# A change to a kernel

A Trainium2 kernel in Tile for eight cores. Each change is traced through the code before it is run; then its result is given, and at the end why.

## The inputs

From the reference program:

~~~python
kernel_name = 'mk_adj_preln_d1_adj_r2_ddd8a1'
~~~

The reference program's inputs, by name, type and shape, before any split over the cores:

~~~text
x: bfloat16 [64, 128, 128]
adj: bfloat16 [64, 128, 128]
L0_gnn_w_se: bfloat16 [3, 128]
L0_gnn_b_se: bfloat16 [3]
L0_gnn_conv1_w: bfloat16 [128, 128, 1]
L0_gnn_bn1_g: bfloat16 [128]
L0_gnn_bn1_b: bfloat16 [128]
L0_gnn_bn1_m: bfloat16 [128]
L0_gnn_bn1_v: bfloat16 [128]
L0_gnn_conv2_w: bfloat16 [128, 128, 17]
L0_gnn_bn2_g: bfloat16 [128]
L0_gnn_bn2_b: bfloat16 [128]
L0_gnn_bn2_m: bfloat16 [128]
L0_gnn_bn2_v: bfloat16 [128]
L0_gnn_w_msg: bfloat16 [128, 128]
L0_gnn_b_msg: bfloat16 [128]
L0_gnn_w_ih: bfloat16 [384, 256]
L0_gnn_b_ih: bfloat16 [384]
L0_gnn_w_hh: bfloat16 [384, 128]
L0_gnn_b_hh: bfloat16 [384]
~~~

## The kernel

This version passes the check below.

~~~python
from contextlib import ExitStack
import concourse.bass as bass
import concourse.tile as tile
from concourse import mybir
from concourse.libnrt import PhysicalAddress
from concourse.replica_groups import get_dma_mask_from_physical, logical_to_physical_core_id
from concourse.masks import make_identity
BF = mybir.dt.bfloat16
F32 = mybir.dt.float32
AF = mybir.ActivationFunctionType
OP = mybir.AluOpType
ET = mybir.EngineType
EPS = 1e-5
NCORE = 8
G = 8
CH = 4
TAPS = [8] + [k for k in range(17) if k != 8]
def input_shard_spec():
    s = ("core_a", "core_b", "hbm")
    return {"x": (s, None, None), "adj": (s, None, None)}
def kernel(tc, ins, outs):
    nc = tc.nc
    out = outs[0]
    p = "L0_gnn_"
    V, S, P, T = nc.vector, nc.scalar, nc.gpsimd, nc.tensor
    with tc.tile_pool(name="const", bufs=1) as cp, \
         tc.tile_pool(name="work", bufs=1) as wp, \
         tc.tile_pool(name="rot", bufs=2) as rp, \
         tc.tile_pool(name="ps", bufs=8, space=bass.MemoryType.PSUM) as pp, \
         ExitStack() as es:
        def ps(name):
            return pp.tile([128, 512], F32, tag="ps", name=name)
        def psb(name):
            return pp.tile([128, 1024], BF, tag="ps", name=name)
        x_sb = wp.tile([128, CH, 2, 128], BF, name="x_sb")
        m_sb = wp.tile([128, CH, 2, 128], BF, name="m_sb")
        w2_sb = cp.tile([128, 128, 17], BF, name="w2_sb")
        w1_sb = cp.tile([128, 128], BF, name="w1_sb")
        wm_sb = cp.tile([128, 128], BF, name="wm_sb")
        wih_sb = cp.tile([128, 3, 256], BF, name="wih_sb")
        whh_sb = cp.tile([128, 3, 128], BF, name="whh_sb")
        wse_sb = cp.tile([3, 128], BF, name="wse_sb")
        prm = cp.tile([128, 14], BF, name="prm")
        bmsg = cp.tile([1, 128], BF, name="bmsg")
        bse = cp.tile([128, 3], BF, name="bse")
        def tokview(ap):
            return ap.rearrange("(c g) (p j) d -> c (g p) j d", c=CH, j=2)
        xv = ins["x"][:, :, :].rearrange("b n d -> (b n) d").rearrange("(c p j) d -> p c (j d)", c=CH, j=2)
        mv = ins["adj"][:, :, :].rearrange("b n d -> (b n) d").rearrange("(c p j) d -> p c (j d)", c=CH, j=2)
        nc.sync.dma_start(out=x_sb[:].rearrange("p c j d -> p c (j d)"), in_=xv)
        nc.scalar.dma_start(out=w1_sb[:], in_=ins[p + "conv1_w"][:, :, :].rearrange("o c k -> o (c k)"))
        col = lambda n: ins[p + n][:].rearrange("(k p) -> p k", p=128)
        for i, n in enumerate(["bn1_g", "bn1_b", "bn1_m", "bn1_v", "bn2_g", "bn2_b", "bn2_m", "bn2_v"]):
            (nc.scalar if i % 2 else nc.gpsimd).dma_start(out=prm[:, i:i + 1], in_=col(n), allow_slow_dma=True) if False else \
                (nc.scalar if i % 2 else nc.gpsimd).dma_start(out=prm[:, i:i + 1], in_=col(n))
        nc.sync.dma_start(out=w2_sb[:].rearrange("o c k -> o (c k)"), in_=ins[p + "conv2_w"][:, :, :].rearrange("o c k -> o (c k)"))
        nc.sync.dma_start(out=wse_sb[:], in_=ins[p + "w_se"][:, :])
        nc.sync.dma_start(out=wm_sb[:], in_=ins[p + "w_msg"][:, :])
        nc.sync.dma_start(out=m_sb[:].rearrange("p c j d -> p c (j d)"), in_=mv)
        nc.sync.dma_start(out=wih_sb[:], in_=ins[p + "w_ih"][:, :].rearrange("(k o) c -> o k c", o=128))
        nc.sync.dma_start(out=whh_sb[:], in_=ins[p + "w_hh"][:, :].rearrange("(k o) c -> o k c", o=128))
        nc.gpsimd.dma_start(out=bmsg[:], in_=ins[p + "b_msg"][:].rearrange("(a d) -> a d", a=1))
        nc.gpsimd.dma_start(out=bse[:], in_=ins[p + "b_se"][:].rearrange("(a d) -> a d", a=1).to_broadcast([128, 3]))
        nc.gpsimd.dma_start(out=prm[:, 8:11], in_=col("b_ih"))
        nc.gpsimd.dma_start(out=prm[:, 11:14], in_=col("b_hh"))
        ident = cp.tile([128, 128], BF, name="ident")
        half = cp.tile([128, 128], BF, name="half")
        nhalf = cp.tile([128, 128], BF, name="nhalf")
        make_identity(nc, ident[:])
        P.tensor_scalar(out=half[:], in0=ident[:], scalar1=0.5, scalar2=None, op0=OP.mult)
        P.tensor_scalar(out=nhalf[:], in0=ident[:], scalar1=-0.5, scalar2=None, op0=OP.mult)
        ones = cp.tile([1, 128], BF, name="ones")
        P.memset(ones[:], 1.0)
        epst = cp.tile([128, 1], F32, name="epst")
        P.memset(epst[:], EPS)
        lnm = cp.tile([128, G, 16], BF, name="lnm")
        rnm = cp.tile([128, G, 144], BF, name="rnm")
        P.memset(lnm[:], 0.0)
        P.memset(rnm[:], 0.0)
        P.memset(lnm[:, :, 3:5], -1.0)
        P.memset(rnm[:, :, 5:7], -1.0)
        st = wp.tile([128, CH * 2, 6], F32, name="st")
        mv2 = wp.tile([128, CH * 2, 2], F32, name="mv2")
        for c in range(CH):
            for j in range(2):
                i = c * 2 + j
                V.bn_stats(out=st[:, i, :], in_=x_sb[:, c, j, :])
                V.bn_aggr(out=mv2[:, i, :], in_=st[:, i, :])
        rstd = wp.tile([128, CH * 2], F32, name="rstd")
        S.activation(out=rstd[:], in_=mv2[:, :, 1], func=AF.Sqrt, bias=epst[:], scale=1.0)
        V.reciprocal(out=rstd[:], in_=rstd[:])
        prf = cp.tile([128, 14], F32, name="prf")
        V.tensor_copy(out=prf[:], in_=prm[:])
        bsc = cp.tile([128, 2], F32, name="bsc")
        bbi = cp.tile([128, 2], F32, name="bbi")
        bnv = prf[:, 0:8].rearrange("p (l q) -> p l q", l=2)
        S.activation(out=bsc[:], in_=bnv[:, :, 3], func=AF.Sqrt, bias=epst[:], scale=1.0)
        V.reciprocal(out=bsc[:], in_=bsc[:])
        V.tensor_tensor(out=bsc[:], in0=bsc[:], in1=bnv[:, :, 0], op=OP.mult)
        V.tensor_tensor(out=bbi[:], in0=bsc[:], in1=bnv[:, :, 2], op=OP.mult)
        V.tensor_tensor(out=bbi[:], in0=bnv[:, :, 1], in1=bbi[:], op=OP.subtract)
        hrz = cp.tile([128, 2], F32, name="hrz")
        V.tensor_tensor(out=hrz[:], in0=prf[:, 8:10], in1=prf[:, 11:13], op=OP.add)
        V.tensor_scalar(out=hrz[:], in0=hrz[:], scalar1=0.5, scalar2=None, op0=OP.mult)
        xn = wp.tile([128, CH, 2, 128], BF, name="xn")
        hT = wp.tile([128, 1024], BF, name="hT")
        for c in range(CH):
            for j in range(2):
                i = c * 2 + j
                V.tensor_scalar(out=xn[:, c, j, :], in0=x_sb[:, c, j, :], scalar1=mv2[:, i, 0:1],
                                scalar2=rstd[:, i:i + 1], op0=OP.subtract, op1=OP.mult)
        for h in range(2):
            pt = psb(f"pxT{h}")
            ptv = pt[:, 0:512].rearrange("d (c j q) -> d c j q", c=2, j=2)
            for c in range(2):
                for j in range(2):
                    T.transpose(ptv[:, c, j, :], xn[:, h * 2 + c, j, :], ident[:])
            for c in range(2):
                o = hT[:, (h * 2 + c) * 256:(h * 2 + c + 1) * 256].rearrange("d (q j) -> d q j", j=2)
                V.tensor_scalar(out=o, in0=ptv[:, c].rearrange("d j q -> d q j"), scalar1=0.0, scalar2=None, op0=OP.max)
        wt = cp.tile([128, 11, 128], BF, name="wt")
        wseT = cp.tile([128, 3], BF, name="wseT")
        srcs = [w1_sb[:], wm_sb[:]] + [wih_sb[:, k, 0:128] for k in range(3)] + \
               [wih_sb[:, k, 128:256] for k in range(3)] + [whh_sb[:, k, :] for k in range(3)]
        pw = psb("pw_a")
        T.transpose(pw[:, 0:128], srcs[0], ident[:])
        V.tensor_copy(out=wt[:, 0, :], in_=pw[:, 0:128])
        pw = psb("pw_se")
        T.transpose(pw[:, 0:3], wse_sb[:], ident[0:3, 0:3])
        V.tensor_copy(out=wseT[:], in_=pw[:, 0:3])
        w2p = cp.tile([128, 17, 128], BF, name="w2p")
        w2T = cp.tile([128, 17, 128], BF, name="w2T")
        for a, b in ((0, 6), (6, 12), (12, 17)):
            S.activation(out=w2p[:, a:b, :], in_=w2_sb[:, :, a:b].rearrange("o c k -> o k c"), func=AF.Copy, scale=bsc[:, 1:2])
        for a, b in ((0, 8), (8, 16), (16, 17)):
            pw = psb(f"pw2_{a}")
            for k in range(a, b):
                T.transpose(pw[:, (k - a) * 128:(k - a + 1) * 128], w2p[:, k, :], ident[:])
            V.tensor_copy(out=w2T[:, a:b, :].rearrange("c k o -> c (k o)"), in_=pw[:, 0:(b - a) * 128])
        pw = psb("pw_m")
        T.transpose(pw[:, 0:128], srcs[1], ident[:])
        V.tensor_copy(out=wt[:, 1, :], in_=pw[:, 0:128])
        h1 = wp.tile([128, 1024], BF, name="h1")
        for h in range(2):
            pc = ps(f"pc1_{h}")
            T.matmul(pc[:], wt[:, 0, :], hT[:, h * 512:(h + 1) * 512], start=True, stop=True)
            S.activation(out=h1[:, h * 512:(h + 1) * 512], in_=pc[:], func=AF.Relu, bias=bbi[:, 0:1], scale=bsc[:, 0:1])
        pse = ps("pse")
        psv = pse[:, 0:24].rearrange("m (g k) -> m g k", g=G)
        for g in range(G):
            T.matmul(psv[:, g, :], hT[:, g * 128:(g + 1) * 128], wseT[:], start=True, stop=True)
        sb = lnm[:, :, 0:3]
        V.tensor_tensor(out=sb, in0=psv, in1=bse[:].unsqueeze(1).to_broadcast([128, G, 3]), op=OP.add)
        V.tensor_scalar(out=rnm[:, :, 0:3], in0=sb, scalar1=2.0, scalar2=None, op0=OP.mult)
        sq = wp.tile([128, G, 3], F32, name="sq")
        sqs = wp.tile([128, G], F32, name="sqs")
        V.tensor_tensor(out=sq[:], in0=sb, in1=sb, op=OP.mult)
        V.tensor_reduce(out=sqs[:], in_=sq[:], axis=mybir.AxisListType.X, op=OP.add)
        V.tensor_copy(out=rnm[:, :, 3], in_=sqs[:])
        V.tensor_tensor(out=rnm[:, :, 4], in0=sqs[:], in1=rnm[:, :, 3], op=OP.subtract)
        V.tensor_copy(out=lnm[:, :, 5:7], in_=rnm[:, :, 3:5])
        pl = psb("pl")
        T.transpose(pl[:, 0:128], lnm[:].rearrange("m g k -> m (g k)"), ident[:])
        lT = wp.tile([128, 128], BF, name="lT")
        V.tensor_copy(out=lT[:], in_=pl[:, 0:128])
        rT = wp.tile([128, G, 128], BF, name="rT")
        pr = psb("pr")
        rflat = rnm[:].rearrange("m g k -> m (g k)")
        for g in range(G):
            T.transpose(pr[:, g * 128:(g + 1) * 128], rflat[:, g * 128:(g + 1) * 128], ident[:])
        E = wp.tile([128, G, 128], BF, name="E")
        for h in range(2):
            V.tensor_copy(out=rT[:, h * 4:(h + 1) * 4, :].rearrange("r g n -> r (g n)"), in_=pr[:, h * 512:(h + 1) * 512])
            px = ps(f"px{h}")
            T.matmul(px[:], lT[:], rT[:, h * 4:(h + 1) * 4, :].rearrange("r g n -> r (g n)"), start=True, stop=True)
            S.activation(out=E[:, h * 4:(h + 1) * 4, :].rearrange("m g n -> m (g n)"), in_=px[:], func=AF.Exp)
        msg = wp.tile([128, G, 128], BF, name="msg")
        for h in range(2):
            pm = ps(f"pm{h}")
            T.matmul(pm[:], ones[:], bmsg[:].unsqueeze(1).to_broadcast([1, 4, 128]), start=True, stop=False)
            for g in range(4):
                T.matmul(pm[:, g * 128:(g + 1) * 128], hT[:, (h * 4 + g) * 128:(h * 4 + g + 1) * 128], wt[:, 1, :], start=False, stop=(g == 3))
            S.activation(out=msg[:, h * 4:(h + 1) * 4, :].rearrange("m g d -> m (g d)"), in_=pm[:], func=AF.Relu)
        A = wp.tile([128, G, 128], BF, name="A")
        for h in range(2):
            pt = psb(f"pmT{h}")
            ptv = pt[:, 0:512].rearrange("d (c j q) -> d c j q", c=2, j=2)
            for c in range(2):
                for j in range(2):
                    T.transpose(ptv[:, c, j, :], m_sb[:, h * 2 + c, j, :], ident[:])
            for c in range(2):
                cc_ = h * 2 + c
                o = A[:, cc_ * 2:cc_ * 2 + 2, :].rearrange("m g n -> m (g n)").rearrange("m (q j) -> m q j", j=2)
                e = E[:, cc_ * 2:cc_ * 2 + 2, :].rearrange("m g n -> m (g n)").rearrange("m (q j) -> m q j", j=2)
                V.tensor_tensor(out=o, in0=ptv[:, c].rearrange("m j q -> m q j"), in1=e, op=OP.mult)
        nmpT = wp.tile([128, 1024], BF, name="nmpT")
        for h in range(2):
            pn = ps(f"pn{h}")
            for g in range(4):
                T.matmul(pn[:, g * 128:(g + 1) * 128], msg[:, h * 4 + g, :], A[:, h * 4 + g, :], start=True, stop=True)
            V.tensor_copy(out=nmpT[:, h * 512:(h + 1) * 512], in_=pn[:])
        for a, b in ((2, 8), (8, 11)):
            pw = psb(f"pwg{a}")
            for k in range(a, b):
                T.transpose(pw[:, (k - a) * 128:(k - a + 1) * 128], srcs[k], ident[:])
            V.tensor_copy(out=wt[:, a:b, :].rearrange("c k o -> c (k o)"), in_=pw[:, 0:(b - a) * 128])
        recv = wp.tile([128, CH, NCORE - 1, 256], BF, name="recv")
        ov = out[:, :, :].rearrange("b n d -> (b n) d").rearrange("(r c p j) d -> p c r (j d)", r=NCORE, c=CH, j=2)
        h1v = h1[:].rearrange("c (g n) -> c g n", g=G)
        xcT = wp.tile([128, 1024], BF, name="xcT")
        own = wp.tile([128, CH, 256], BF, name="own")
        tot = sum(mask_to0(0, r)[1] for r in range(1, NCORE))
        cc = es.enter_context(tc.collective(replica_groups=[list(range(8))], shared_outs=[recv[:]], sems=CH))
        for c in range(CH):
            t0 = c * 256
            sl = slice(t0, t0 + 256)
            pc = ps(f"pc2_{c}")
            pcv = pc[:, 0:256].rearrange("o (g n) -> o g n", g=2)
            T.matmul(pc[:, 0:256], ident[:], hT[:, sl], start=True, stop=False)
            for k in range(17):
                s = k - 8
                lo, hi = max(0, -s), min(128, 128 - s)
                T.matmul(pcv[:, :, lo:hi], w2T[:, k, :], h1v[:, c * 2:c * 2 + 2, lo + s:hi + s], start=False, stop=(k == 16))
            S.activation(out=xcT[:, sl], in_=pc[:, 0:256], func=AF.Relu, bias=bbi[:, 1:2])
            prz = ps(f"prz{c}")
            pnn = ps(f"pnn{c}")
            xs = [(2, nmpT, 5), (0, hT, 8), (1, xcT, 2)]
            for q in range(2):
                for i, (src, b) in enumerate(((hT, 8), (nmpT, 5), (xcT, 2))):
                    T.matmul(prz[:, q * 256:(q + 1) * 256], wt[:, b + q, :], src[:, sl], start=(i == 0), stop=(i == 2))
            T.matmul(pnn[:, 256:512], wt[:, 10, :], hT[:, sl], start=True, stop=True)
            r = rp.tile([128, 256], BF, name="r")
            z = rp.tile([128, 256], BF, name="z")
            S.activation(out=r[:], in_=prz[:, 0:256], func=AF.Tanh, bias=hrz[:, 0:1], scale=0.5)
            r1 = rp.tile([128, 256], BF, name="r1")
            V.tensor_scalar(out=r1[:], in0=r[:], scalar1=1.0, scalar2=None, op0=OP.add)
            rg = rp.tile([128, 256], BF, name="rg")
            V.scalar_tensor_tensor(out=rg[:], in0=pnn[:, 256:512], scalar=prf[:, 13:14], in1=r1[:], op0=OP.add, op1=OP.mult)
            S.activation(out=z[:], in_=prz[:, 256:512], func=AF.Tanh, bias=hrz[:, 1:2], scale=0.5)
            pg = ps(f"pg{c}")
            T.matmul(pg[:, 0:256], wt[:, 7, :], nmpT[:, sl], start=True, stop=False)
            T.matmul(pg[:, 0:256], wt[:, 4, :], xcT[:, sl], start=False, stop=False)
            T.matmul(pg[:, 0:256], half[:], rg[:], start=False, stop=True)
            zh = rp.tile([128, 256], BF, name="zh")
            V.scalar_tensor_tensor(out=zh[:], in0=z[:], scalar=1.0, in1=hT[:, sl], op0=OP.add, op1=OP.mult)
            n = rp.tile([128, 256], BF, name="n")
            S.activation(out=n[:], in_=pg[:, 0:256], func=AF.Tanh, bias=prf[:, 10:11])
            w = rp.tile([128, 256], BF, name="w")
            V.scalar_tensor_tensor(out=w[:], in0=z[:], scalar=1.0, in1=n[:], op0=OP.subtract, op1=OP.mult)
            po = ps(f"po{c}")
            for j in range(2):
                T.matmul(po[:, j * 128:(j + 1) * 128], zh[:].rearrange("d (q j) -> d q j", j=2)[:, :, j], half[:], start=True, stop=False)
                T.matmul(po[:, j * 128:(j + 1) * 128], w[:].rearrange("d (q j) -> d q j", j=2)[:, :, j], nhalf[:], start=False, stop=True)
            V.tensor_tensor(out=own[:, c, :], in0=po[:, 0:256], in1=x_sb[:, c, :, :].rearrange("p j d -> p (j d)"), op=OP.add)
            for arm in tc.SwitchCoreId([ET.Pool, ET.SP], n=128):
                rank = arm.logical % 8
                base = arm.logical - rank
                if rank == 0:
                    if c == 0:
                        cc.wait_entry_barrier(synchronizes=[recv[:]])
                    cc.wait_inc(cc.sems[c], tot, acquire=[recv[:, c]])
                    nc.sync.dma_start(out=ov[:, c, 0], in_=own[:, c])
                    nc.sync.dma_start(out=ov[:, c, 1:], in_=recv[:, c])
                else:
                    dst = logical_to_physical_core_id(base, arm.node_id_4)
                    pa = PhysicalAddress.from_phys(dst, node_id=arm.node_id_4)
                    assert pa.rid == arm.pa.rid
                    mask = get_dma_mask_from_physical(arm.pa.phys, dst)
                    cc.remote_dma(recv[:, c, rank - 1, :], own[:, c, :], remote_sem=cc.sems[c],
                                  pid=pa.pnc, routing_id=pa.rid, dma_engine_mask=mask)
def mask_to0(base, r):
    m = get_dma_mask_from_physical(logical_to_physical_core_id(base + r, 0), logical_to_physical_core_id(base, 0))
    return m, bin(m).count("1")
~~~

## The check

Each version is built for the chip and then run in the instruction-level simulator with its race detector on. The run must end, and the outputs must be finite and agree with the reference within bounds. A version can fail by a data race, a semaphore race, a deadlock, NaN or inf, wrong values, a read of memory that it has not written, or a refusal by the build. The simulator fills memory that was never written with NaN and refuses most reads of bytes that still belong to an earlier tile. Tile gives a tile its slot at its first write; tiles of one tag take their slots in the order in which the code first writes them, while other ready work may be reordered; a deadlock over slots is found when the kernel is built.

## Change 1, to the kernel above

~~~diff
--- before.py
+++ after.py
@@ -28,10 +28,15 @@
          tc.tile_pool(name="rot", bufs=2) as rp, \
          tc.tile_pool(name="ps", bufs=8, space=bass.MemoryType.PSUM) as pp, \
          ExitStack() as es:
-        def ps(name):
-            return pp.tile([128, 512], F32, tag="ps", name=name)
-        def psb(name):
-            return pp.tile([128, 1024], BF, tag="ps", name=name)
+        def ps(name, tag="ps", bufs=5):
+            return pp.tile([128, 512], F32, tag=tag, bufs=bufs, name=name)
+        def psb(name, tag="ps", bufs=5):
+            return pp.tile([128, 1024], BF, tag=tag, bufs=bufs, name=name)
+        wz = cp.tile([128, 512], BF, name="wz")
+        epst = cp.tile([128, 1], F32, name="epst")
+        junk = cp.tile([128, 2], F32, name="junk")
+        V.memset(epst[:], EPS)
+        V.memset(wz[:], 0.0)
         x_sb = wp.tile([128, CH, 2, 128], BF, name="x_sb")
         m_sb = wp.tile([128, CH, 2, 128], BF, name="m_sb")
         w2_sb = cp.tile([128, 128, 17], BF, name="w2_sb")
@@ -40,213 +45,299 @@
         wih_sb = cp.tile([128, 3, 256], BF, name="wih_sb")
         whh_sb = cp.tile([128, 3, 128], BF, name="whh_sb")
         wse_sb = cp.tile([3, 128], BF, name="wse_sb")
-        prm = cp.tile([128, 14], BF, name="prm")
+        bn = {q: cp.tile([128, 2], BF, name=f"bn{q}") for q in "vgmb"}
+        bih = cp.tile([128, 3], BF, name="bih")
+        bhh = cp.tile([128, 3], BF, name="bhh")
         bmsg = cp.tile([1, 128], BF, name="bmsg")
         bse = cp.tile([128, 3], BF, name="bse")
-        def tokview(ap):
-            return ap.rearrange("(c g) (p j) d -> c (g p) j d", c=CH, j=2)
+        ident = cp.tile([128, 128], BF, name="ident")
+        make_identity(nc, ident[:])
         xv = ins["x"][:, :, :].rearrange("b n d -> (b n) d").rearrange("(c p j) d -> p c (j d)", c=CH, j=2)
         mv = ins["adj"][:, :, :].rearrange("b n d -> (b n) d").rearrange("(c p j) d -> p c (j d)", c=CH, j=2)
-        nc.sync.dma_start(out=x_sb[:].rearrange("p c j d -> p c (j d)"), in_=xv)
-        nc.scalar.dma_start(out=w1_sb[:], in_=ins[p + "conv1_w"][:, :, :].rearrange("o c k -> o (c k)"))
         col = lambda n: ins[p + n][:].rearrange("(k p) -> p k", p=128)
-        for i, n in enumerate(["bn1_g", "bn1_b", "bn1_m", "bn1_v", "bn2_g", "bn2_b", "bn2_m", "bn2_v"]):
-            (nc.scalar if i % 2 else nc.gpsimd).dma_start(out=prm[:, i:i + 1], in_=col(n), allow_slow_dma=True) if False else \
-                (nc.scalar if i % 2 else nc.gpsimd).dma_start(out=prm[:, i:i + 1], in_=col(n))
+        def bnload(eng, l, q):
+            eng.dma_start(out=bn[q][:, l - 1:l], in_=col(f"bn{l}_{q}"))
+        xf = x_sb[:].rearrange("p c j d -> p c (j d)")
+        nc.sync.dma_start(out=xf[:, 0:2], in_=xv[:, 0:2])
+        bnload(nc.scalar, 1, "v")
         nc.sync.dma_start(out=w2_sb[:].rearrange("o c k -> o (c k)"), in_=ins[p + "conv2_w"][:, :, :].rearrange("o c k -> o (c k)"))
+        bnload(nc.scalar, 2, "v")
+        nc.sync.dma_start(out=xf[:, 2:4], in_=xv[:, 2:4])
+        S.activation(out=junk[:, 0:1], in_=epst[:], func=AF.Sqrt)
+        bnload(nc.scalar, 1, "g")
+        nc.sync.dma_start(out=w1_sb[:], in_=ins[p + "conv1_w"][:, :, :].rearrange("o c k -> o (c k)"))
+        bnload(nc.scalar, 2, "g")
+        for q in "mb":
+            for l in (1, 2):
+                bnload(nc.gpsimd, l, q)
+        nc.gpsimd.dma_start(out=bse[:], in_=ins[p + "b_se"][:].rearrange("(a d) -> a d", a=1).to_broadcast([128, 3]))
         nc.sync.dma_start(out=wse_sb[:], in_=ins[p + "w_se"][:, :])
+        nc.sync.dma_start(out=m_sb[:].rearrange("p c j d -> p c (j d)"), in_=mv)
         nc.sync.dma_start(out=wm_sb[:], in_=ins[p + "w_msg"][:, :])
-        nc.sync.dma_start(out=m_sb[:].rearrange("p c j d -> p c (j d)"), in_=mv)
         nc.sync.dma_start(out=wih_sb[:], in_=ins[p + "w_ih"][:, :].rearrange("(k o) c -> o k c", o=128))
         nc.sync.dma_start(out=whh_sb[:], in_=ins[p + "w_hh"][:, :].rearrange("(k o) c -> o k c", o=128))
-        nc.gpsimd.dma_start(out=bmsg[:], in_=ins[p + "b_msg"][:].rearrange("(a d) -> a d", a=1))
-        nc.gpsimd.dma_start(out=bse[:], in_=ins[p + "b_se"][:].rearrange("(a d) -> a d", a=1).to_broadcast([128, 3]))
-        nc.gpsimd.dma_start(out=prm[:, 8:11], in_=col("b_ih"))
-        nc.gpsimd.dma_start(out=prm[:, 11:14], in_=col("b_hh"))
-        ident = cp.tile([128, 128], BF, name="ident")
+        nc.sync.dma_start(out=bmsg[:], in_=ins[p + "b_msg"][:].rearrange("(a d) -> a d", a=1))
+        nc.sync.dma_start(out=bih[:], in_=col("b_ih"))
+        nc.sync.dma_start(out=bhh[:], in_=col("b_hh"))
+        es.enter_context(tc.manual_schedule(engines={ET.PE, ET.Activation, ET.DVE}))
         half = cp.tile([128, 128], BF, name="half")
         nhalf = cp.tile([128, 128], BF, name="nhalf")
-        make_identity(nc, ident[:])
-        P.tensor_scalar(out=half[:], in0=ident[:], scalar1=0.5, scalar2=None, op0=OP.mult)
-        P.tensor_scalar(out=nhalf[:], in0=ident[:], scalar1=-0.5, scalar2=None, op0=OP.mult)
         ones = cp.tile([1, 128], BF, name="ones")
-        P.memset(ones[:], 1.0)
-        epst = cp.tile([128, 1], F32, name="epst")
-        P.memset(epst[:], EPS)
         lnm = cp.tile([128, G, 16], BF, name="lnm")
         rnm = cp.tile([128, G, 144], BF, name="rnm")
-        P.memset(lnm[:], 0.0)
-        P.memset(rnm[:], 0.0)
-        P.memset(lnm[:, :, 3:5], -1.0)
-        P.memset(rnm[:, :, 5:7], -1.0)
+        diag = cp.tile([128, 128], BF, name="diag")
         st = wp.tile([128, CH * 2, 6], F32, name="st")
         mv2 = wp.tile([128, CH * 2, 2], F32, name="mv2")
-        for c in range(CH):
+        sd = wp.tile([128, CH * 2], F32, name="sd")
+        rstd = wp.tile([128, CH * 2], F32, name="rstd")
+        nmr = wp.tile([128, CH * 2], F32, name="nmr")
+        bsd = cp.tile([128, 2], F32, name="bsd")
+        brs = cp.tile([128, 2], F32, name="brs")
+        bsc = cp.tile([128, 2], F32, name="bsc")
+        bsm = cp.tile([128, 2], F32, name="bsm")
+        bbi = cp.tile([128, 2], F32, name="bbi")
+        hrz = cp.tile([128, 2], F32, name="hrz")
+        hrt = cp.tile([128, 2], F32, name="hrt")
+        nb = cp.tile([128, 2], F32, name="nb")
+        xn = wp.tile([128, CH, 2, 128], BF, name="xn")
+        hT = wp.tile([128, 1024], BF, name="hT")
+        h1 = wp.tile([128, 1024], BF, name="h1")
+        xcT = wp.tile([128, 1024], BF, name="xcT")
+        nmpT = wp.tile([128, 1024], BF, name="nmpT")
+        wt = cp.tile([128, 11, 128], BF, name="wt")
+        wseT = cp.tile([128, 3], BF, name="wseT")
+        w2p = cp.tile([128, 17, 128], BF, name="w2p")
+        w2T = cp.tile([128, 17, 128], BF, name="w2T")
+        E = wp.tile([128, G, 128], BF, name="E")
+        A = wp.tile([128, G, 128], BF, name="A")
+        msg = wp.tile([128, G, 128], BF, name="msg")
+        lT = wp.tile([128, 128], BF, name="lT")
+        rT = wp.tile([128, G, 128], BF, name="rT")
+        sq = wp.tile([128, G, 3], F32, name="sq")
+        sqs = wp.tile([128, G], F32, name="sqs")
+        own = wp.tile([128, CH, 256], BF, name="own")
+        recv = wp.tile([128, CH, NCORE - 1, 256], BF, name="recv")
+        V.memset(rnm[:], 0.0)
+        V.memset(lnm[:], 0.0)
+        V.memset(lnm[:, :, 3:5], -1.0)
+        V.memset(rnm[:, :, 5:7], -1.0)
+        V.memset(ones[:], 1.0)
+        V.tensor_scalar(out=half[:], in0=ident[:], scalar1=0.5, scalar2=None, op0=OP.mult)
+        V.tensor_scalar(out=nhalf[:], in0=ident[:], scalar1=-0.5, scalar2=None, op0=OP.mult)
+        def stats(c):
             for j in range(2):
                 i = c * 2 + j
                 V.bn_stats(out=st[:, i, :], in_=x_sb[:, c, j, :])
                 V.bn_aggr(out=mv2[:, i, :], in_=st[:, i, :])
-        rstd = wp.tile([128, CH * 2], F32, name="rstd")
-        S.activation(out=rstd[:], in_=mv2[:, :, 1], func=AF.Sqrt, bias=epst[:], scale=1.0)
-        V.reciprocal(out=rstd[:], in_=rstd[:])
-        prf = cp.tile([128, 14], F32, name="prf")
-        V.tensor_copy(out=prf[:], in_=prm[:])
-        bsc = cp.tile([128, 2], F32, name="bsc")
-        bbi = cp.tile([128, 2], F32, name="bbi")
-        bnv = prf[:, 0:8].rearrange("p (l q) -> p l q", l=2)
-        S.activation(out=bsc[:], in_=bnv[:, :, 3], func=AF.Sqrt, bias=epst[:], scale=1.0)
-        V.reciprocal(out=bsc[:], in_=bsc[:])
-        V.tensor_tensor(out=bsc[:], in0=bsc[:], in1=bnv[:, :, 0], op=OP.mult)
-        V.tensor_tensor(out=bbi[:], in0=bsc[:], in1=bnv[:, :, 2], op=OP.mult)
-        V.tensor_tensor(out=bbi[:], in0=bnv[:, :, 1], in1=bbi[:], op=OP.subtract)
-        hrz = cp.tile([128, 2], F32, name="hrz")
-        V.tensor_tensor(out=hrz[:], in0=prf[:, 8:10], in1=prf[:, 11:13], op=OP.add)
-        V.tensor_scalar(out=hrz[:], in0=hrz[:], scalar1=0.5, scalar2=None, op0=OP.mult)
-        xn = wp.tile([128, CH, 2, 128], BF, name="xn")
-        hT = wp.tile([128, 1024], BF, name="hT")
-        for c in range(CH):
+        def rs(h, part):
+            sl = slice(h * 4, h * 4 + 4)
+            if part == 0:
+                S.activation(out=sd[:, sl], in_=mv2[:, sl, 1], func=AF.Sqrt, bias=epst[:], scale=1.0)
+            else:
+                V.reciprocal(out=rstd[:, sl], in_=sd[:, sl])
+                V.scalar_tensor_tensor(out=nmr[:, sl], in0=mv2[:, sl, 0], scalar=-1.0, in1=rstd[:, sl], op0=OP.mult, op1=OP.mult)
+        def norm(c, eng):
             for j in range(2):
                 i = c * 2 + j
-                V.tensor_scalar(out=xn[:, c, j, :], in0=x_sb[:, c, j, :], scalar1=mv2[:, i, 0:1],
-                                scalar2=rstd[:, i:i + 1], op0=OP.subtract, op1=OP.mult)
-        for h in range(2):
-            pt = psb(f"pxT{h}")
-            ptv = pt[:, 0:512].rearrange("d (c j q) -> d c j q", c=2, j=2)
-            for c in range(2):
-                for j in range(2):
-                    T.transpose(ptv[:, c, j, :], xn[:, h * 2 + c, j, :], ident[:])
-            for c in range(2):
-                o = hT[:, (h * 2 + c) * 256:(h * 2 + c + 1) * 256].rearrange("d (q j) -> d q j", j=2)
-                V.tensor_scalar(out=o, in0=ptv[:, c].rearrange("d j q -> d q j"), scalar1=0.0, scalar2=None, op0=OP.max)
-        wt = cp.tile([128, 11, 128], BF, name="wt")
-        wseT = cp.tile([128, 3], BF, name="wseT")
-        srcs = [w1_sb[:], wm_sb[:]] + [wih_sb[:, k, 0:128] for k in range(3)] + \
-               [wih_sb[:, k, 128:256] for k in range(3)] + [whh_sb[:, k, :] for k in range(3)]
-        pw = psb("pw_a")
-        T.transpose(pw[:, 0:128], srcs[0], ident[:])
-        V.tensor_copy(out=wt[:, 0, :], in_=pw[:, 0:128])
-        pw = psb("pw_se")
-        T.transpose(pw[:, 0:3], wse_sb[:], ident[0:3, 0:3])
-        V.tensor_copy(out=wseT[:], in_=pw[:, 0:3])
-        w2p = cp.tile([128, 17, 128], BF, name="w2p")
-        w2T = cp.tile([128, 17, 128], BF, name="w2T")
-        for a, b in ((0, 6), (6, 12), (12, 17)):
-            S.activation(out=w2p[:, a:b, :], in_=w2_sb[:, :, a:b].rearrange("o c k -> o k c"), func=AF.Copy, scale=bsc[:, 1:2])
-        for a, b in ((0, 8), (8, 16), (16, 17)):
+                if eng is V:
+                    V.tensor_scalar(out=xn[:, c, j, :], in0=x_sb[:, c, j, :], scalar1=mv2[:, i, 0:1],
+                                    scalar2=rstd[:, i:i + 1], op0=OP.subtract, op1=OP.mult)
+                else:
+                    S.activation(out=xn[:, c, j, :], in_=x_sb[:, c, j, :], func=AF.Relu,
+                                 scale=rstd[:, i:i + 1], bias=nmr[:, i:i + 1])
+        def xT(c):
+            pt = psb(f"pxT{c}")
+            ptv = pt[:, 0:256].rearrange("d (j q) -> d j q", j=2)
+            for j in range(2):
+                T.transpose(ptv[:, j, :], xn[:, c, j, :], ident[:])
+            return ptv
+        def xTev(c, ptv, eng):
+            o = hT[:, c * 256:(c + 1) * 256].rearrange("d (q j) -> d q j", j=2)
+            i = ptv.rearrange("d j q -> d q j")
+            if eng is V:
+                V.tensor_scalar(out=o, in0=i, scalar1=0.0, scalar2=None, op0=OP.max)
+            else:
+                S.activation(out=o, in_=i, func=AF.Relu)
+        def conv1(c):
+            pc = ps(f"pc1_{c}")
+            T.matmul(pc[:, 0:256], wt[:, 0, :], hT[:, c * 256:(c + 1) * 256], start=True, stop=True)
+            return pc
+        def conv1ev(c, pc, eng):
+            o = h1[:, c * 256:(c + 1) * 256]
+            if eng is V:
+                V.tensor_scalar(out=o, in0=pc[:, 0:256], scalar1=bbi[:, 0:1], scalar2=0.0, op0=OP.add, op1=OP.max)
+            else:
+                S.activation(out=o, in_=pc[:, 0:256], func=AF.Relu, bias=bbi[:, 0:1])
+        def w2perm(a, b):
+            P.tensor_copy(out=w2p[:, a:b, :], in_=w2_sb[:, :, a:b].rearrange("o c k -> o k c"))
+        def w2tr(a, b):
             pw = psb(f"pw2_{a}")
             for k in range(a, b):
                 T.transpose(pw[:, (k - a) * 128:(k - a + 1) * 128], w2p[:, k, :], ident[:])
-            V.tensor_copy(out=w2T[:, a:b, :].rearrange("c k o -> c (k o)"), in_=pw[:, 0:(b - a) * 128])
-        pw = psb("pw_m")
-        T.transpose(pw[:, 0:128], srcs[1], ident[:])
-        V.tensor_copy(out=wt[:, 1, :], in_=pw[:, 0:128])
-        h1 = wp.tile([128, 1024], BF, name="h1")
-        for h in range(2):
-            pc = ps(f"pc1_{h}")
-            T.matmul(pc[:], wt[:, 0, :], hT[:, h * 512:(h + 1) * 512], start=True, stop=True)
-            S.activation(out=h1[:, h * 512:(h + 1) * 512], in_=pc[:], func=AF.Relu, bias=bbi[:, 0:1], scale=bsc[:, 0:1])
+            return pw
+        def wev(dst, pw, n, eng):
+            (V.tensor_copy if eng is V else S.copy)(out=dst, in_=pw[:, 0:n])
+        for t in range(8):
+            pwz = ps(f"pwz{t}")
+            T.matmul(pwz[:], wz[:, 0:128], wz[:], start=True, stop=True)
+        stats(0)
+        stats(1)
+        S.activation(out=bsd[:], in_=bn["v"][:], func=AF.Sqrt, bias=epst[:], scale=1.0)
+        rs(0, 0)
+        V.reciprocal(out=brs[:], in_=bsd[:])
+        V.tensor_tensor(out=bsc[:], in0=brs[:], in1=bn["g"][:], op=OP.mult)
+        rs(0, 1)
+        norm(0, V)
+        norm(1, S)
+        if True:
+            V.tensor_scalar(out=diag[:], in0=ident[:], scalar1=bsc[:, 0:1], scalar2=None, op0=OP.mult)
+        for a, b in ((0, 6), (6, 12), (12, 17)):
+            w2perm(a, b)
+        pw1 = ps("pw1")
+        T.matmul(pw1[:, 0:128], w1_sb[:], diag[:], start=True, stop=True)
+        t0 = xT(0)
+        t1 = xT(1)
+        wev(wt[:, 0, :], pw1, 128, V)
+        xTev(0, t0, V)
+        xTev(1, t1, S)
+        V.tensor_tensor(out=bsm[:], in0=bsc[:], in1=bn["m"][:], op=OP.mult)
+        V.tensor_tensor(out=bbi[:], in0=bn["b"][:], in1=bsm[:], op=OP.subtract)
+        pA = w2tr(0, 6)
+        c0 = conv1(0)
+        c1 = conv1(1)
+        stats(2)
+        wev(w2T[:, 0:6, :].rearrange("c k o -> c (k o)"), pA, 768, V)
+        conv1ev(0, c0, S)
+        stats(3)
+        rs(1, 0)
+        conv1ev(1, c1, S)
+        pB = w2tr(6, 12)
+        rs(1, 1)
+        norm(2, V)
+        norm(3, S)
+        wev(w2T[:, 6:12, :].rearrange("c k o -> c (k o)"), pB, 768, V)
+        pC = w2tr(12, 17)
+        wev(w2T[:, 12:17, :].rearrange("c k o -> c (k o)"), pC, 640, V)
+        h1v = h1[:].rearrange("c (g n) -> c g n", g=G)
+        def conv2(c):
+            t0 = c * 256
+            pc = ps(f"pc2_{c}", tag="cv", bufs=2)
+            pcv = pc[:, 0:256].rearrange("o (g n) -> o g n", g=2)
+            for k in TAPS:
+                s = k - 8
+                lo, hi = max(0, -s), min(128, 128 - s)
+                T.matmul(pcv[:, :, lo:hi], w2T[:, k, :], h1v[:, c * 2:c * 2 + 2, lo + s:hi + s], start=(k == 8), stop=(k == 16))
+            xr = rp.tile([128, 256], BF, name="xr")
+            V.scalar_tensor_tensor(out=xr[:], in0=pc[:, 0:256], scalar=bsc[:, 1:2], in1=hT[:, t0:t0 + 256], op0=OP.mult, op1=OP.add)
+            V.tensor_scalar(out=xcT[:, t0:t0 + 256], in0=xr[:], scalar1=bbi[:, 1:2], scalar2=0.0, op0=OP.add, op1=OP.max)
+        t2 = xT(2)
+        t3 = xT(3)
+        xTev(2, t2, V)
+        xTev(3, t3, S)
         pse = ps("pse")
+        pseb = pse[:].bitcast(BF)
+        T.transpose(pseb[:, 512:515], wse_sb[:], ident[0:3, 0:3])
+        V.tensor_copy(out=wseT[:], in_=pseb[:, 512:515])
+        S.activation(out=junk[:, 1:2], in_=epst[:], func=AF.Exp)
+        conv2(0)
         psv = pse[:, 0:24].rearrange("m (g k) -> m g k", g=G)
         for g in range(G):
             T.matmul(psv[:, g, :], hT[:, g * 128:(g + 1) * 128], wseT[:], start=True, stop=True)
+        c2 = conv1(2)
+        c3 = conv1(3)
         sb = lnm[:, :, 0:3]
         V.tensor_tensor(out=sb, in0=psv, in1=bse[:].unsqueeze(1).to_broadcast([128, G, 3]), op=OP.add)
         V.tensor_scalar(out=rnm[:, :, 0:3], in0=sb, scalar1=2.0, scalar2=None, op0=OP.mult)
-        sq = wp.tile([128, G, 3], F32, name="sq")
-        sqs = wp.tile([128, G], F32, name="sqs")
         V.tensor_tensor(out=sq[:], in0=sb, in1=sb, op=OP.mult)
         V.tensor_reduce(out=sqs[:], in_=sq[:], axis=mybir.AxisListType.X, op=OP.add)
         V.tensor_copy(out=rnm[:, :, 3], in_=sqs[:])
         V.tensor_tensor(out=rnm[:, :, 4], in0=sqs[:], in1=rnm[:, :, 3], op=OP.subtract)
         V.tensor_copy(out=lnm[:, :, 5:7], in_=rnm[:, :, 3:5])
+        conv1ev(2, c2, V)
+        conv1ev(3, c3, V)
+        pwm = psb("pwm")
+        T.transpose(pwm[:, 0:128], wm_sb[:], ident[:])
+        V.tensor_copy(out=wt[:, 1, :], in_=pwm[:, 0:128])
+        pmk = psb("pmk", tag="mk", bufs=1)
+        pmv = pmk[:].rearrange("d (c j q) -> d c j q", c=CH, j=2)
+        for c in range(CH):
+            for j in range(2):
+                T.transpose(pmv[:, c, j, :], m_sb[:, c, j, :], ident[:])
+        conv2(1)
         pl = psb("pl")
         T.transpose(pl[:, 0:128], lnm[:].rearrange("m g k -> m (g k)"), ident[:])
-        lT = wp.tile([128, 128], BF, name="lT")
-        V.tensor_copy(out=lT[:], in_=pl[:, 0:128])
-        rT = wp.tile([128, G, 128], BF, name="rT")
         pr = psb("pr")
         rflat = rnm[:].rearrange("m g k -> m (g k)")
         for g in range(G):
             T.transpose(pr[:, g * 128:(g + 1) * 128], rflat[:, g * 128:(g + 1) * 128], ident[:])
-        E = wp.tile([128, G, 128], BF, name="E")
-        for h in range(2):
-            V.tensor_copy(out=rT[:, h * 4:(h + 1) * 4, :].rearrange("r g n -> r (g n)"), in_=pr[:, h * 512:(h + 1) * 512])
-            px = ps(f"px{h}")
-            T.matmul(px[:], lT[:], rT[:, h * 4:(h + 1) * 4, :].rearrange("r g n -> r (g n)"), start=True, stop=True)
-            S.activation(out=E[:, h * 4:(h + 1) * 4, :].rearrange("m g n -> m (g n)"), in_=px[:], func=AF.Exp)
-        msg = wp.tile([128, G, 128], BF, name="msg")
+        V.tensor_copy(out=lT[:], in_=pl[:, 0:128])
+        V.tensor_copy(out=rT[:].rearrange("r g n -> r (g n)"), in_=pr[:])
         for h in range(2):
             pm = ps(f"pm{h}")
             T.matmul(pm[:], ones[:], bmsg[:].unsqueeze(1).to_broadcast([1, 4, 128]), start=True, stop=False)
             for g in range(4):
                 T.matmul(pm[:, g * 128:(g + 1) * 128], hT[:, (h * 4 + g) * 128:(h * 4 + g + 1) * 128], wt[:, 1, :], start=False, stop=(g == 3))
             S.activation(out=msg[:, h * 4:(h + 1) * 4, :].rearrange("m g d -> m (g d)"), in_=pm[:], func=AF.Relu)
-        A = wp.tile([128, G, 128], BF, name="A")
         for h in range(2):
-            pt = psb(f"pmT{h}")
-            ptv = pt[:, 0:512].rearrange("d (c j q) -> d c j q", c=2, j=2)
-            for c in range(2):
-                for j in range(2):
-                    T.transpose(ptv[:, c, j, :], m_sb[:, h * 2 + c, j, :], ident[:])
-            for c in range(2):
-                cc_ = h * 2 + c
-                o = A[:, cc_ * 2:cc_ * 2 + 2, :].rearrange("m g n -> m (g n)").rearrange("m (q j) -> m q j", j=2)
-                e = E[:, cc_ * 2:cc_ * 2 + 2, :].rearrange("m g n -> m (g n)").rearrange("m (q j) -> m q j", j=2)
-                V.tensor_tensor(out=o, in0=ptv[:, c].rearrange("m j q -> m q j"), in1=e, op=OP.mult)
-        nmpT = wp.tile([128, 1024], BF, name="nmpT")
-        for h in range(2):
+            px = ps(f"px{h}")
+            T.matmul(px[:], lT[:], rT[:, h * 4:(h + 1) * 4, :].rearrange("r g n -> r (g n)"), start=True, stop=True)
+            S.activation(out=E[:, h * 4:(h + 1) * 4, :].rearrange("m g n -> m (g n)"), in_=px[:], func=AF.Exp)
+        srcs = [w1_sb[:], wm_sb[:]] + [wih_sb[:, k, 0:128] for k in range(3)] + \
+               [wih_sb[:, k, 128:256] for k in range(3)] + [whh_sb[:, k, :] for k in range(3)]
+        for a, b in ((2, 8), (8, 11)):
+            pw = psb(f"pwg{a}")
+            for k in range(a, b):
+                T.transpose(pw[:, (k - a) * 128:(k - a + 1) * 128], srcs[k], ident[:])
+            wev(wt[:, a:b, :].rearrange("c k o -> c (k o)"), pw, (b - a) * 128, V)
+        V.tensor_tensor(out=hrt[:], in0=bih[:, 0:2], in1=bhh[:, 0:2], op=OP.add)
+        V.tensor_scalar(out=hrz[:], in0=hrt[:], scalar1=0.5, scalar2=None, op0=OP.mult)
+        V.tensor_copy(out=nb[:, 0:1], in_=bih[:, 2:3])
+        V.tensor_copy(out=nb[:, 1:2], in_=bhh[:, 2:3])
+        for c in range(CH):
+            o = A[:, c * 2:c * 2 + 2, :].rearrange("m g n -> m (g n)").rearrange("m (q j) -> m q j", j=2)
+            e = E[:, c * 2:c * 2 + 2, :].rearrange("m g n -> m (g n)").rearrange("m (q j) -> m q j", j=2)
+            V.tensor_tensor(out=o, in0=pmv[:, c].rearrange("m j q -> m q j"), in1=e, op=OP.mult)
+        conv2(2)
+        def nmp(h):
             pn = ps(f"pn{h}")
             for g in range(4):
                 T.matmul(pn[:, g * 128:(g + 1) * 128], msg[:, h * 4 + g, :], A[:, h * 4 + g, :], start=True, stop=True)
             V.tensor_copy(out=nmpT[:, h * 512:(h + 1) * 512], in_=pn[:])
-        for a, b in ((2, 8), (8, 11)):
-            pw = psb(f"pwg{a}")
-            for k in range(a, b):
-                T.transpose(pw[:, (k - a) * 128:(k - a + 1) * 128], srcs[k], ident[:])
-            V.tensor_copy(out=wt[:, a:b, :].rearrange("c k o -> c (k o)"), in_=pw[:, 0:(b - a) * 128])
-        recv = wp.tile([128, CH, NCORE - 1, 256], BF, name="recv")
         ov = out[:, :, :].rearrange("b n d -> (b n) d").rearrange("(r c p j) d -> p c r (j d)", r=NCORE, c=CH, j=2)
-        h1v = h1[:].rearrange("c (g n) -> c g n", g=G)
-        xcT = wp.tile([128, 1024], BF, name="xcT")
-        own = wp.tile([128, CH, 256], BF, name="own")
         tot = sum(mask_to0(0, r)[1] for r in range(1, NCORE))
         cc = es.enter_context(tc.collective(replica_groups=[list(range(8))], shared_outs=[recv[:]], sems=CH))
-        for c in range(CH):
-            t0 = c * 256
-            sl = slice(t0, t0 + 256)
-            pc = ps(f"pc2_{c}")
-            pcv = pc[:, 0:256].rearrange("o (g n) -> o g n", g=2)
-            T.matmul(pc[:, 0:256], ident[:], hT[:, sl], start=True, stop=False)
-            for k in range(17):
-                s = k - 8
-                lo, hi = max(0, -s), min(128, 128 - s)
-                T.matmul(pcv[:, :, lo:hi], w2T[:, k, :], h1v[:, c * 2:c * 2 + 2, lo + s:hi + s], start=False, stop=(k == 16))
-            S.activation(out=xcT[:, sl], in_=pc[:, 0:256], func=AF.Relu, bias=bbi[:, 1:2])
+        L = {}
+        def gA(c):
+            sl = slice(c * 256, c * 256 + 256)
             prz = ps(f"prz{c}")
             pnn = ps(f"pnn{c}")
-            xs = [(2, nmpT, 5), (0, hT, 8), (1, xcT, 2)]
             for q in range(2):
                 for i, (src, b) in enumerate(((hT, 8), (nmpT, 5), (xcT, 2))):
                     T.matmul(prz[:, q * 256:(q + 1) * 256], wt[:, b + q, :], src[:, sl], start=(i == 0), stop=(i == 2))
             T.matmul(pnn[:, 256:512], wt[:, 10, :], hT[:, sl], start=True, stop=True)
+            T.matmul(pnn[:, 0:256], wt[:, 7, :], nmpT[:, sl], start=True, stop=False)
+            T.matmul(pnn[:, 0:256], wt[:, 4, :], xcT[:, sl], start=False, stop=False)
             r = rp.tile([128, 256], BF, name="r")
             z = rp.tile([128, 256], BF, name="z")
             S.activation(out=r[:], in_=prz[:, 0:256], func=AF.Tanh, bias=hrz[:, 0:1], scale=0.5)
             r1 = rp.tile([128, 256], BF, name="r1")
             V.tensor_scalar(out=r1[:], in0=r[:], scalar1=1.0, scalar2=None, op0=OP.add)
             rg = rp.tile([128, 256], BF, name="rg")
-            V.scalar_tensor_tensor(out=rg[:], in0=pnn[:, 256:512], scalar=prf[:, 13:14], in1=r1[:], op0=OP.add, op1=OP.mult)
+            V.scalar_tensor_tensor(out=rg[:], in0=pnn[:, 256:512], scalar=nb[:, 1:2], in1=r1[:], op0=OP.add, op1=OP.mult)
             S.activation(out=z[:], in_=prz[:, 256:512], func=AF.Tanh, bias=hrz[:, 1:2], scale=0.5)
-            pg = ps(f"pg{c}")
-            T.matmul(pg[:, 0:256], wt[:, 7, :], nmpT[:, sl], start=True, stop=False)
-            T.matmul(pg[:, 0:256], wt[:, 4, :], xcT[:, sl], start=False, stop=False)
-            T.matmul(pg[:, 0:256], half[:], rg[:], start=False, stop=True)
             zh = rp.tile([128, 256], BF, name="zh")
             V.scalar_tensor_tensor(out=zh[:], in0=z[:], scalar=1.0, in1=hT[:, sl], op0=OP.add, op1=OP.mult)
+            L[c] = (pnn, rg, z, zh)
+        def gB(c):
+            pnn, rg, z, zh = L[c]
+            T.matmul(pnn[:, 0:256], half[:], rg[:], start=False, stop=True)
             n = rp.tile([128, 256], BF, name="n")
-            S.activation(out=n[:], in_=pg[:, 0:256], func=AF.Tanh, bias=prf[:, 10:11])
+            S.activation(out=n[:], in_=pnn[:, 0:256], func=AF.Tanh, bias=nb[:, 0:1])
             w = rp.tile([128, 256], BF, name="w")
             V.scalar_tensor_tensor(out=w[:], in0=z[:], scalar=1.0, in1=n[:], op0=OP.subtract, op1=OP.mult)
+            L[c] = (zh, w)
+        def gC(c):
+            zh, w = L[c]
             po = ps(f"po{c}")
             for j in range(2):
                 T.matmul(po[:, j * 128:(j + 1) * 128], zh[:].rearrange("d (q j) -> d q j", j=2)[:, :, j], half[:], start=True, stop=False)
@@ -268,6 +359,21 @@
                     mask = get_dma_mask_from_physical(arm.pa.phys, dst)
                     cc.remote_dma(recv[:, c, rank - 1, :], own[:, c, :], remote_sem=cc.sems[c],
                                   pid=pa.pnc, routing_id=pa.rid, dma_engine_mask=mask)
+        nmp(0)
+        gA(0)
+        nmp(1)
+        conv2(3)
+        gB(0)
+        gA(1)
+        gC(0)
+        gB(1)
+        gA(2)
+        gC(1)
+        gB(2)
+        gA(3)
+        gC(2)
+        gB(3)
+        gC(3)
 def mask_to0(base, r):
     m = get_dma_mask_from_physical(logical_to_physical_core_id(base + r, 0), logical_to_physical_core_id(base, 0))
     return m, bin(m).count("1")
~~~

### Trace

1. The diff, in order.
 - `ps`/`psb` gain `tag` and `bufs`: tag `ps` 5, `cv` 2, `mk` 1.
 - New tiles `wz`, `epst`, `junk`; `epst` and `wz` are set on Vector.
 - `prm`/`prf` are split into `bn[v,g,m,b]`, `bih`, `bhh`, and later `nb`. DMAs are reordered and `x` is loaded in two halves.
 - `tc.manual_schedule` on PE, Activation and DVE.
 - The memsets and `half`/`nhalf` move from Pool to Vector.
 - Layer norm is split into `stats`, `rs`, `norm`, `xT`, `xTev`. The conv1 scale folds into `diag`; the conv2 scale moves to evacuation; `w2p` becomes a Pool copy.
 - `pse` also holds the `wse` transpose. All mask transposes go to `pmk`.
 - The gate loop is split into `gA`, `gB`, `gC`, with `pg` merged into `pnn[:, 0:256]`. `gC` keeps the send/receive block.

2. PSUM space. Each tile is 512 fp32 or 1024 bf16, that is 2048 bytes, one bank. 5 + 2 + 1 = 8 banks, and the Trainium skill's PSUM page gives 8 per partition. It fits exactly.

3. Can the fixed engine order deadlock over slots? If no first write in code order finds all slots held by tiles still to be accessed, code order is itself a valid schedule. Tag `ps`:
 - `pwz0..7`: never read, so each ends at its own matmul.
 - `pw1`, `pxT0`, `pxT1`: 3 live, then evacuated.
 - `pw2_0`, `pc1_0`, `pc1_1`: 3 live, all read before `pw2_6`.
 - `pw2_6` and `pw2_12`: one at a time. `pxT2`, `pxT3`: 2.
 - `pse`, `pc1_2`, `pc1_3`: 3, all read before `pwm`.
 - `pl`, `pr`: 2. Then `pm`, `px`, `pwg` singly.
 - `pn0`, then `prz0`, `pnn0`. `pn1` comes while `pnn0` lives: 2. `gB(0)` ends `pnn0` before `gA(1)` opens `prz1`, `pnn1`; `gC(0)` adds `po0` beside `pnn1`: 2. The last trip `gA(3)`, `gC(2)`, `gB(3)`, `gC(3)` repeats this.
 
 The peak is 3 of 5. `cv` holds one tile at a time, and `mk` has one tile in total.

4. Rotating SBUF tiles have two slots. `zh0` is written in `gA(0)` and read in `gC(0)`, with `zh1` written in `gA(1)` between: 2 live. `zh2` is written in `gA(2)`, after `gC(0)`. `w0` is read in `gC(0)` before `gB(1)` writes `w1`. `z` and `rg` end in `gB(c)` before `gA(c+1)`. `xr` ends inside `conv2`. No cycle appears.

5. Split parameters. `eng.dma_start(out=bn[q][:, l - 1:l], in_=col(f"bn{l}_{q}"))` must fill both columns of four tiles. `v` and `g` come from four scalar calls, `m` and `b` from the gpsimd loops, l = 1, 2. All eight columns are written before `S.activation(out=bsd[:], in_=bn["v"][:]...)`. `bih` and `bhh` are loaded whole; `nb` columns 0 and 1 are written before `gA`. Nothing is unwritten. The halves `xf[:, 0:2]` and `xf[:, 2:4]` cover all four chunks.

6. Normalization. The scalar form computes relu(x·rstd + nmr), with `nmr` = (mean·−1)·rstd, so it equals relu((x−mean)·rstd). The second relu in `xTev` changes nothing, and `xn` has no other reader. `rs(0, ...)` covers columns 0:4, chunks 0 and 1; `rs(1, ...)` runs after `stats(2)` and `stats(3)`.

7. conv1. `T.matmul(pw1[:, 0:128], w1_sb[:], diag[:]...)` gives `w1_sb.T @ diag`: element (c,o) is w1[o,c]·bsc[o]. That is the old transposed weight with the scale folded in. Rounding `diag` to bf16 costs about 2^-9 per channel, the order of the other bf16 roundings here. The Vector evacuation adds `bbi[:, 0:1]` and takes max with 0, matching Relu.

8. conv2. `w2p` is now unscaled, copied SBUF to SBUF on Pool, legal there. `TAPS` begins with 8, where s = 0, lo = 0, hi = 128, so `start=(k == 8)` covers both groups fully. Tap 0 then writes columns 8:128 without start, adding; the last tap, 16, writes 0:120 with stop. `xr` is pc·bsc2 + hT, then `+ bbi[:, 1:2]` and max 0. This equals the old sum with its identity matmul. Weight slices 0:6, 6:12, 12:17 fill all 17 taps before `conv2(0)`; widths 768, 768, 640 match.

9. Is `h1` ready? `conv2(0)` reads columns 0:256 and `conv2(1)` 256:512, written by `conv1ev(0)` and `conv1ev(1)` beforehand. `conv1ev(2)` and `conv1ev(3)` precede `conv2(2)` and `conv2(3)`. `gA(3)` reads `xcT` 768:1024, written by `conv2(3)` earlier in the call list. `nmp(1)` precedes `gA(2)`. The reads close.

10. `pse` double use. The transpose writes bf16 slots 512:515, bytes 1024 to 1030; the skill's PSUM page says an odd count zeroes the next half-word, slot 515, which nobody reads. The scores occupy bytes 0 to 96. Their matmuls need `wseT`, which the Vector copy out of `pse` produces, so that read ends before PE returns to the bank. Each score matmul has its own start and stop and accumulates nothing. Transpose input and output are both bf16.

11. `pnn` sharing. Does the second start destroy the `hT` product in columns 256:512? That group is finished at `start=True, stop=True`. The start on 0:256 clears bits over the bank, not data, by the PSUM page. No later start touches this bank before `gB`: `nmp(1)`, `conv2(3)` and other tiles use their own banks. So `half[:] @ rg` with `start=False` adds, since the bits of 0:256 are set by the two earlier matmuls. The Vector read of 256:512 falls after PE's two partial matmuls and before the one needing `rg`; Tile's bank tracking orders different engines in one bank. By the same page the hardware allows a synchronised read during an open group, and the group in 256:512 is already finished.

12. `pmk`: four chunks times two transposes of 128 columns fill 1024 bf16. Nothing accumulates, and `pmv[:, c]` is read once per chunk after `E` is written. The product has one PSUM input and one SBUF input. `conv2`'s `scalar_tensor_tensor` likewise has only one PSUM tensor.

13. Vector memsets of `lnm` and `rnm` precede the -1 columns and the feature writes in Vector order. `pl` and `pr` are transposed after `lnm[:, :, 5:7]` is copied. The block-diagonal pitch 144 and slice 128 are unchanged.

14. Gates. Weight indices 8,9 / 5,6 / 2,3 for r and z, then 10, 7, 4, match the old ones. `nb[:, 0:1]` and `nb[:, 1:2]` replace `prf` columns 10 and 13 with the same values.

15. Collective. `gC` runs c = 0, 1, 2, 3, so the `c == 0` entry wait still comes first. `cc.sems[c]`, `tot`, `own[:, c]` and `recv[:, c]` keep their pairing, and each semaphore has one wait. The arms run on Pool and SP, outside the manual set. The internals of `tc.manual_schedule` are not printed; nothing printed conflicts with it.

16. Weighing. No fault was found. The riskiest new access is the late accumulation into `pnn[:, 0:256]`; it closes on `start=False` after two matmuls that set those bits, with no other start in that bank. The remaining doubt is the unprinted scheduling context and the small rounding changes. The forecast is a pass.

Verdict before the run: it passes the check (chance of passing: 88 in 100).

### Result

The version passed the check.

## Why change 1 passed

A near version was refused by the build:

~~~text
AssertionError: matmul output must be fp32 out.dtype=bfloat16
~~~

From that version to this one:

~~~diff
--- before.py
+++ after.py
@@ -86,5 +86,5 @@
         lnm = cp.tile([128, G, 16], BF, name="lnm")
         rnm = cp.tile([128, G, 144], BF, name="rnm")
-        diag = cp.tile([128, 2, 128], BF, name="diag")
+        diag = cp.tile([128, 128], BF, name="diag")
         st = wp.tile([128, CH * 2, 6], F32, name="st")
         mv2 = wp.tile([128, CH * 2, 2], F32, name="mv2")
@@ -174,5 +174,5 @@
             pw = psb(f"pw2_{a}")
             for k in range(a, b):
-                T.matmul(pw[:, (k - a) * 128:(k - a + 1) * 128], w2p[:, k, :], diag[:, 1, :], start=True, stop=True)
+                T.transpose(pw[:, (k - a) * 128:(k - a + 1) * 128], w2p[:, k, :], ident[:])
             return pw
         def wev(dst, pw, n, eng):
@@ -190,10 +190,10 @@
         norm(0, V)
         norm(1, S)
-        for q in (0, 1):
-            V.tensor_scalar(out=diag[:, q, :], in0=ident[:], scalar1=bsc[:, q:q + 1], scalar2=None, op0=OP.mult)
+        if True:
+            V.tensor_scalar(out=diag[:], in0=ident[:], scalar1=bsc[:, 0:1], scalar2=None, op0=OP.mult)
         for a, b in ((0, 6), (6, 12), (12, 17)):
             w2perm(a, b)
-        pw1 = psb("pw1")
-        T.matmul(pw1[:, 0:128], w1_sb[:], diag[:, 0, :], start=True, stop=True)
+        pw1 = ps("pw1")
+        T.matmul(pw1[:, 0:128], w1_sb[:], diag[:], start=True, stop=True)
         t0 = xT(0)
         t1 = xT(1)
@@ -224,10 +224,11 @@
             pc = ps(f"pc2_{c}", tag="cv", bufs=2)
             pcv = pc[:, 0:256].rearrange("o (g n) -> o g n", g=2)
-            T.matmul(pc[:, 0:256], ident[:], hT[:, t0:t0 + 256], start=True, stop=False)
-            for k in range(17):
+            for k in TAPS:
                 s = k - 8
                 lo, hi = max(0, -s), min(128, 128 - s)
-                T.matmul(pcv[:, :, lo:hi], w2T[:, k, :], h1v[:, c * 2:c * 2 + 2, lo + s:hi + s], start=False, stop=(k == 16))
-            S.activation(out=xcT[:, t0:t0 + 256], in_=pc[:, 0:256], func=AF.Relu, bias=bbi[:, 1:2])
+                T.matmul(pcv[:, :, lo:hi], w2T[:, k, :], h1v[:, c * 2:c * 2 + 2, lo + s:hi + s], start=(k == 8), stop=(k == 16))
+            xr = rp.tile([128, 256], BF, name="xr")
+            V.scalar_tensor_tensor(out=xr[:], in0=pc[:, 0:256], scalar=bsc[:, 1:2], in1=hT[:, t0:t0 + 256], op0=OP.mult, op1=OP.add)
+            V.tensor_scalar(out=xcT[:, t0:t0 + 256], in0=xr[:], scalar1=bbi[:, 1:2], scalar2=0.0, op0=OP.add, op1=OP.max)
         t2 = xT(2)
         t3 = xT(3)
~~~

The easiest place to break was moving the BN scales without breaking operand types. The message states the deciding rule: `matmul output must be fp32`. In the near version, `pw1 = psb("pw1")` and the `psb(f"pw2_{a}")` tile inside `w2tr` were bf16 outputs of `T.matmul` against `diag`. The message names no instruction; both sites break the rule, and `pw1` is likely the first met, as its call stands before `w2tr(0, 6)`.

Here `pw1 = ps("pw1")` is F32, so `T.matmul(pw1[:, 0:128], w1_sb[:], diag[:]...)` is legal. `w2tr` keeps its bf16 tile but uses `T.transpose`, which the PSUM page lets write the input dtype uncast.

A plain transpose cannot carry the conv2 scale, so it moves to evacuation: `scalar=bsc[:, 1:2], in1=hT[:, t0:t0 + 256], op0=OP.mult, op1=OP.add`. The old identity matmul of `hT` had to leave the accumulation, or it would be scaled too. The start then passes to tap 8, the only tap with lo = 0 and hi = 128, first in `TAPS`.

The other risk, the late add into `pnn[:, 0:256]`, holds because no start follows in that bank.

The trace in hindsight. The forecast was right. Steps 7 and 8 decide it on values, but step 7 never says that `ps("pw1")` is F32, the fact the near version lacked; step 10 checks dtype only for the `wse` transpose. Step 3 holds: in code order no more than 3 tiles of tag `ps` are live at once, and `pm`, `px` and `pwg` each come singly. One detail of step 1 is false: `epst` is not a new tile, since the kernel above already has it; the change only moves it up and sets it on Vector in place of Pool. Nothing in the verdict rests on that. Step 15 rested on the unprinted `tc.manual_schedule`; the pass settles that doubt for the build and simulator. Chip behaviour: not run.

To carry over. When a scale is folded into a weight transpose by replacing the identity with a diagonal matmul, check that the PSUM output tile is fp32; if the transpose stays, check that the scale is applied before or after it, and to the convolution term alone.
